# A change to a kernel

A Trainium2 kernel in raw Bass. Each change is traced through the code before it is run; then its result is given, and at the end why.

## The inputs

The reference program's inputs, by name, type and shape:

~~~text
L0_attn_x: float32 [16, 256, 128]
L0_attn_ln1_w: float32 [128]
L0_attn_ln1_b: float32 [128]
L0_attn_Wqk: float32 [32, 128]
L0_attn_bqk: float32 [32]
L0_attn_Wv: float32 [256, 128]
L0_attn_bv: float32 [256]
L0_attn_Wg: float32 [256, 128]
L0_attn_bg: float32 [256]
L0_attn_Wo: float32 [128, 256]
L0_attn_bo: float32 [128]
L0_attn_ln2_w: float32 [128]
L0_attn_ln2_b: float32 [128]
L0_attn_gamma: float32 [4, 32]
L0_attn_beta: float32 [4, 32]
L0_attn_pos_emb: float32 [65]
L0_ffn_Wr: float32 [128, 8]
L0_ffn_br: float32 [8]
L0_ffn_W1: float32 [8, 128, 512]
L0_ffn_b1: float32 [8, 512]
L0_ffn_g1: float32 [8, 512]
L0_ffn_be1: float32 [8, 512]
L0_ffn_W2: float32 [8, 512, 128]
L0_ffn_b2: float32 [8, 128]
L0_ffn_g2: float32 [8, 128]
L0_ffn_be2: float32 [8, 128]
L1_attn_Wd_q_w: float32 [128, 64]
L1_attn_Wd_q_b: float32 [64]
L1_attn_Wu_q_w: float32 [64, 128]
L1_attn_Wu_q_b: float32 [128]
L1_attn_Wq_r_w: float32 [64, 128]
L1_attn_Wq_r_b: float32 [128]
L1_attn_Wk_r_w: float32 [128, 128]
L1_attn_Wk_r_b: float32 [128]
L1_attn_Wd_kv_w: float32 [128, 64]
L1_attn_Wd_kv_b: float32 [64]
L1_attn_Wu_k_w: float32 [64, 128]
L1_attn_Wu_k_b: float32 [128]
L1_attn_Wu_v_w: float32 [64, 128]
L1_attn_Wu_v_b: float32 [128]
L1_attn_Wo_w: float32 [128, 128]
L1_attn_Wo_b: float32 [128]
L1_ffn_gate_w: float32 [8, 128]
L1_ffn_experts_gate_up: float32 [8, 352, 128]
L1_ffn_experts_down: float32 [8, 128, 176]
L1_ffn_shared_gate_w: float32 [352, 128]
L1_ffn_shared_up_w: float32 [352, 128]
L1_ffn_shared_down_w: float32 [128, 352]
L1_ffn_shared_expert_gate_w: float32 [1, 128]
~~~

## The kernel

This version passes the check below. Parts that the changes do not touch are left out, as marked.

~~~python
from collections import namedtuple
from contextlib import ExitStack
import numpy as np
import concourse.bass as bass
from concourse import mybir
F32 = mybir.dt.float32
F32R = mybir.dt.float32r
U32 = mybir.dt.uint32
I32 = mybir.dt.int32
ALU = mybir.AluOpType
ACT = mybir.ActivationFunctionType
AX = mybir.AxisListType
P = 128
B, S, D = 16, 256, 128
NT = B * S // P
# ... lines 16 to 19 left out
F = 512
# ... lines 21 to 27 left out
        self.sem, self.base = sem, 0
    def at(self, n):
        return n + self.base
# ... lines 31 to 41 left out
class Space:
    def __init__(self, tensor, at=0):
        self.tensor, self.at = tensor, at
    def take(self, parts, *shape):
        n = int(np.prod(shape))
        ap = self.tensor[0:parts, self.at:self.at + n]
        self.at += n
        assert self.at <= self.tensor.shape[1]
        names = "abcd"[:len(shape)]
        if len(shape) > 1:
            ap = ap.rearrange(f"p ({' '.join(names)}) -> p {' '.join(names)}", **dict(zip(names, shape)))
        return ap
# ... lines 54 to 67 left out
    per = 6 if twice else 2
# ... lines 69 to 90 left out
        ins = dve.tensor_scalar(xn[:, j, 0:width], p.X[:, g * n + j, 0:width], p.ln_mv[:, j, 0:1],
                                r[:, j:j + 1], ALU.subtract, ALU.mult)
    ins.then_inc(p.ln_free.sem, 1)
def x_transpose(pe, p, g, xn, bank, n=TG):
    pe.wait_ge(p.ln_free.sem, p.ln_free.at(g + 1))
    for j in range(n):
        ins = pe.transpose(bank[:, j * P:(j + 1) * P], xn[:, j, :], p.ident)
# ... lines 98 to 112 left out
        ins = pe.matmul(out, p.xl[:, par, c], wh, start=False, stop=True)
    ins.then_inc(p.lg.sem, 1)
def router_exp(act, p, g):
    act.wait_ge(p.rt1.sem, p.rt1.at(10 * g + 6))
    act.activation(p.rt_e[:], p.rt_d[:], ACT.Exp).then_inc(p.rte.sem, 1)
# ... lines 118 to 151 left out
REGION = B * S + P
# ... lines 153 to 161 left out
        ins = pe.transpose(p.bk[6][:, j * P:(j + 1) * P], xn[:, par, j, :], p.ident)
# ... lines 163 to 165 left out
        ins = pe.matmul(p.bk[4][:, j * NL:j * NL + n_log], p.xT[:, j * P:(j + 1) * P], p.wr_f[:, 0:n_log],
                        start=True, stop=True)
# ... lines 168 to 172 left out
    pe.matmul(out, p.before, m, start=True, stop=False)
# ... lines 174 to 181 left out
def route_exp_act(act, p, g):
    act.wait_ge(p.route_top.sem, p.route_top.at(10 * g + 6))
    act.activation(p.rt_e[:], p.rt_d[:], ACT.Exp).then_inc(p.route_e.sem, 1)
def route_stats_dve(dve, p, g, par, first=False):
    if not first:
# ... lines 187 to 199 left out
def route_apply_dve(dve, p, g, par, xn, width, first=False):
    if not first:
# ... lines 202 to 204 left out
        ins = dve.tensor_scalar(xn[:, par, j, 0:width], p.X[:, g * TG + j, 0:width], p.route_mv[:, par, j, 0:1],
                                p.route_r[:, par, j:j + 1], ALU.subtract, ALU.mult)
# ... lines 207 to 336 left out
    for par in range(2):
# ... lines 338 to 350 left out
    for row in rows:
        sp.dma_start(p.xs[bass.ds(row, P), :], p.zeros[:]).then_inc(p.zeroed.sem, 16)
def tiles_load_sp(sp, p, k, par, first=False):
    rows = [sp.value_load(p.tile_row[0:1, bass.ds(k * TG + j, 1)], min_val=0, max_val=XS_ROWS - P) for j in range(TG)]
    if first:
# ... lines 356 to 360 left out
    for j, row in enumerate(rows):
# ... lines 362 to 391 left out
        ins = pe.transpose(p.bk[6][:, j * P:(j + 1) * P], p.slots[:, par, j, :], p.ident)
# ... lines 393 to 402 left out
def moe_t2(pe, p, k, j, first):
    pe.wait_ge(p.act_r.sem, p.act_r.at(4 * k + j + 1))
    if not first or j >= 2:
        pe.wait_ge(p.act_t.sem, p.act_t.at(4 * k + j - 1))
    for c in range(FC):
        ins = pe.transpose(p.bk[2 + j % 2][:, c * P:(c + 1) * P], p.r[:, j, c * P:(c + 1) * P], p.ident)
# ... lines 409 to 412 left out
        ins = pe.matmul(p.bk[4 + par][:, j * P:(j + 1) * P], p.rT[:, j % 2, c * P:(c + 1) * P],
                        p.w2c[:, bass.ds((e * FC + c) * D, D)], start=(c == 0), stop=(c == FC - 1))
    ins.then_inc(p.outl.sem, 1)
def moe_pe_unit(pe, p, k, par, first=False, ahead=True, last=False):
    word = unit_word(pe, p, k)
    for j in range(TG):
        moe_t2(pe, p, k, j, first and par == 0)
        if j == 0 and not (first and par == 0):
            moe_t3(pe, p, k - 1, expert_of(word, 0), 1 - par, TG - 1)
        if j == 1 and not first:
# ... lines 423 to 433 left out
def moe_experts_pe(pe, p):
# ... lines 435 to 440 left out
    for k in range(2):
        moe_pe_unit(pe, p, k, k, first=True)
# ... lines 443 to 453 left out
def moe_act_unit(act, p, k, par, ahead=True, last=False):
# ... lines 455 to 486 left out
def moe_b(dve, p, k, par, first=False):
# ... lines 488 to 490 left out
    if not first:
# ... lines 492 to 512 left out
def moe_dve_unit(dve, p, k, par, ahead=True):
# ... lines 514 to 518 left out
def moe_experts_dve(dve, p):
# ... lines 520 to 526 left out
    moe_b(dve, p, 0, 0, first=True)
# ... lines 528 to 530 left out
    moe_b(dve, p, 1, 1, first=True)
# ... lines 532 to 551 left out
def moe_u(eng, p, k, par, passed, done, first=False):
    word = unit_word(eng, p, k)
    eng.wait_ge(p.dve_c.sem, p.dve_c.at(NC * k + NC))
    if not first:
        eng.wait_ge(p.ystored[par].sem, p.ystored[par].at(8 * (k - par)))
    for n, table in enumerate((p.g2b, p.be2b)):
# ... lines 558 to 564 left out
def moe_pool_unit(pool, p, k, par, first=False):
    moe_r(pool, p, k, par)
    moe_u(pool, p, k - 2, par, p.pool_passed, p.pl_u, first)
    moe_g(pool, p, k - 1, 1 - par)
def moe_experts_pool(pool, p):
# ... lines 570 to 572 left out
    for k in range(2, 4):
        moe_pool_unit(pool, p, k, k % 2, first=True)
# ... lines 575 to 580 left out
def moe_pe_group(pe, p, g, par, weights, last=False):
# ... lines 582 to 611 left out
def moe_dve_group(dve, p, g, par, weights, first=False, ahead=2):
# ... lines 613 to 615 left out
    if ahead >= 1:
        route_apply_dve(dve, p, g + 1, 1 - par, p.xn, P - 1, first)
# ... lines 618 to 624 left out
def moe_dve(dve, p, weights, prepare):
# ... lines 626 to 633 left out
    moe_dve_group(dve, p, 0, 0, weights, first=True)
# ... lines 635 to 649 left out
def moe_pool_group(pool, p, g, par, ahead=True):
# ... lines 651 to 704 left out
        ins = pe.matmul(p.bk[0][:, 0:D], p.ones_f[:], p.w2c[:, bass.ds((e * FC + c) * D, D)],
                        start=(c == 0), stop=(c == FC - 1))
# ... lines 707 to 709 left out
        ins = pe.matmul(p.bk[2][:, 0:D], p.be1s[:, c * P:(c + 1) * P], p.sc[:, bass.ds((e * FC + c) * D, D)],
                        start=(c == 0), stop=(c == FC - 1))
# ... lines 712 to 725 left out
    for w_h, w_l, bank, done, freed in ((p.wgh, p.wgl, p.bk[c % 2], p.gt_rows, p.silu_d),
                                        (p.wuh, p.wul, p.bk[2 + c % 2], p.up_rows, p.hid_d)):
# ... lines 728 to 741 left out
        ins = pe.transpose(p.bk[6][:, j * P:(j + 1) * P], f32(p.gw[:, j, :]), p.ident)
# ... lines 743 to 747 left out
    bank = p.bk[4 if routed else 5]
# ... lines 749 to 753 left out
        ins = pe.matmul(bank[:, j * P:(j + 1) * P], p.hT[0:m, c % HRING, j * P:(j + 1) * P],
                        p.wd[0:m, c * D:(c + 1) * D], start=(c in (0, NRC) and j == 0),
                        stop=(c in (NRC - 1, NCH - 1)), skip_group_check=True)
# ... lines 757 to 800 left out
def router_shared_exp(act, p, g):
    act.activation(p.rt_g[:], p.rt_l[:, :, E], ACT.Exp, scale=-1.0).then_inc(p.rtg.sem, 1)
# ... lines 803 to 928 left out
NB2 = 2
NQ = 2 * QK
def ga_project_pe(pe, p, b):
    pe.wait_ge(p.ga_xc.sem, p.ga_xc.at(b + 1))
    pe.wait_ge(p.ga_qk.sem, p.ga_qk.at(b))
    pe.matmul(p.bk[0][:, S:2 * S], p.ga_w[:, 0:2 * NQ], p.ga_xa[:], start=True, stop=True).then_inc(p.ga_qkp.sem, 1)
# ... lines 935 to 949 left out
        ins = pe.transpose(p.bk[7][:, q * P:(q + 1) * P], p.ga_g[:, q // 2, (q % 2) * P:(q % 2 + 1) * P], p.ident)
# ... lines 951 to 959 left out
def ga_warm_pe(pe, p, n):
    for _ in range(n):
        pe.matmul(p.bk[5][:, 0:S], p.w1h[:, 0:P], p.w1h[:, 0:S], start=True, stop=True)
def ga_pe_element(pe, p, b, par, behind=True, last=False):
# ... lines 964 to 967 left out
    for t in range(NB2):
        c = slice(t * P, (t + 1) * P)
        ins = pe.matmul(p.bk[4][:, S + t * P:S + (t + 1) * P], rp[0:QK, 1, c], rp[0:QK, 0, c], start=True, stop=True)
# ... lines 971 to 975 left out
        ins = pe.transpose(p.bk[6][:, t * NQ:(t + 1) * NQ], rp[:, 1, t * P:(t + 1) * P], p.ident[0:NQ, 0:NQ])
# ... lines 977 to 989 left out
        ins = pe.matmul(p.bk[4][0:NQ, 0:H], p.ga_k[:, t * NQ:(t + 1) * NQ], vg[:, t, 0:H],
                        start=(t == 0), stop=(t == NB2 - 1))
# ... lines 992 to 1003 left out
        ins = pe.matmul(o, rp[QK:NQ, 0, c], p.ga_s[QK:NQ, :], start=False, stop=True)
# ... lines 1005 to 1018 left out
def ga_x_act(act, p, b):
    act.wait_ge(p.xt.sem, p.xt.at(b + 1))
    act.wait_ge(p.ga_vgp.sem, p.ga_vgp.at(NB2 * b))
    act.activation(p.ga_xa[:], p.bk[0][:, 0:S], ACT.Copy).then_inc(p.ga_xc.sem, 1)
def ga_silu_act(act, p, b, par):
    act.wait_ge(p.ga_qkp.sem, p.ga_qkp.at(b + 1))
    act.wait_ge(p.ga_hd.sem, p.ga_hd.at(b))
    act.activation(p.ga_q[:], p.bk[0][:, S:2 * S], ACT.Silu).then_inc(p.ga_qk.sem, 1)
# ... lines 1027 to 1034 left out
def ga_act_element(act, p, b, par, behind=True, last=False):
# ... lines 1036 to 1042 left out
    act.activation(p.ga_s, p.bk[4][0:NQ, 0:H], ACT.Copy, scale=1.0 / S).then_inc(p.ga_kv.sem, 1)
# ... lines 1044 to 1056 left out
def ga_heads_dve(dve, p, b):
    dve.wait_ge(p.ga_qk.sem, p.ga_qk.at(b + 1))
    dve.wait_ge(p.ga_sw.sem, p.ga_sw.at(b))
    dve.tensor_tensor(p.ga_h[:], p.ga_q[:].unsqueeze(1).to_broadcast([P, 2, S]), p.ga_rt[:], ALU.mult)\
# ... lines 1061 to 1065 left out
def ga_moments_dve(dve, p, b):
    dve.wait_ge(p.ga_wop.sem, p.ga_wop.at(b + 1))
    dve.wait_ge(p.ga_x.sem, p.ga_x.at(NB2 * b))
    dve.tensor_tensor(p.ga_yy, p.bk[7][:, 0:S].rearrange("p (t d) -> p t d", t=NB2),
# ... lines 1070 to 1089 left out
def ga_dve_element(dve, p, b, par, behind=2, last=False, more=True, group=None):
    dve.wait_ge(p.ga_scp.sem, p.ga_scp.at(b + 1))
    dve.scalar_tensor_tensor(out=p.ga_a1, in0=p.bk[4][:, S:2 * S].rearrange("p (t k) -> p t k", t=NB2),
# ... lines 1093 to 1104 left out
    if more:
# ... lines 1106 to 1112 left out
    if more:
# ... lines 1114 to 1116 left out
def ga_dve_pair(dve, p, i, first=False, last=False):
    ga_dve_element(dve, p, 2 * i, 0, behind=0 if first else 2, more=not last, group=None if last else i + 1)
    ga_dve_element(dve, p, 2 * i + 1, 1, behind=1 if first else 2, last=last, more=not last)
def ga_dve(dve, p):
    combine_dve(dve, p, 0, p.ga_taken)
    dve.wait_ge(p.comb.sem, p.comb.at(TOP * TG))
    ln_stats(dve, p, 0, NB2)
    ln_apply(dve, p, 0, p.xn[:, 0], P - 1, NB2, True)
    ln_stats(dve, p, 1, NB2)
    ga_heads_dve(dve, p, 0)
    ga_turned_dve(dve, p, 0, 0)
    ln_apply(dve, p, 1, p.xn[:, 0], P - 1, NB2, True)
    ga_dve_pair(dve, p, 0, first=True)
    with dve.Fori(1, B // 2 - 1) as i:
        ga_dve_pair(dve, p, i)
    ga_dve_pair(dve, p, B // 2 - 1, last=True)
    ga_residual_dve(dve, p, B - 2)
    ga_moments_dve(dve, p, B - 1)
    ga_residual_dve(dve, p, B - 1)
def ga_out_pool(pool, p, b):
    pool.wait_ge(p.ga_y.sem, p.ga_y.at(5 * b + 5))
    pool.tensor_tensor(p.ga_ve, p.ga_mv[:, :, 1], p.eps8[:, 0:NB2], ALU.add).then_inc(p.ga_rs.sem, 1)
    pool.wait_ge(p.ga_rs.sem, p.ga_rs.at(2 * b + 1))
    pool.tensor_tensor(p.ga_sc, p.ga_ve, p.neg_half[:, 0:NB2], ALU.pow).then_inc(p.ga_rs.sem, 1)
    x = p.X[:, bass.ds(b * NB2, NB2), :]
    pool.tensor_tensor(x, x, p.ga_b2[:].unsqueeze(1).to_broadcast([P, NB2, D]), ALU.add).then_inc(p.ga_px.sem, 1)
def ga_pool_pair(pool, p, i, first=False, ahead=True, more=True):
    if ahead:
        combine_rows_pool(pool, p, i + 2)
    for k in range(TOP):
        if more:
            ln_scale(pool, p, 2 * i + k + 2, NB2, True)
        if ahead:
            combine_pool(pool, p, i + 2, p.ga_taken, k)
        if not (first and k == 0):
            ga_out_pool(pool, p, 2 * i + k - 1)
def ga_pool(pool, p):
    combine_begin_pool(pool, p, p.ga_taken)
    ln_scale(pool, p, 0, NB2, True)
    ln_scale(pool, p, 1, NB2, True)
    combine_group_pool(pool, p, 1, p.ga_taken)
    ga_pool_pair(pool, p, 0, first=True)
    with pool.Fori(1, NG - 2) as i:
        ga_pool_pair(pool, p, i)
    ga_pool_pair(pool, p, NG - 2, ahead=False)
    ga_pool_pair(pool, p, NG - 1, ahead=False, more=False)
    ga_out_pool(pool, p, B - 1)
def ga_bias_pool(pool, p):
    pool.wait_ge(p.dma_ga.sem, p.dma_ga.at(p.nga))
    pool.tensor_tensor(p.ga_bias[:], p.ga_bias[:], p.ga_mask[:], ALU.add).then_inc(p.gab.sem, 1)
def ga_weights_pe(pe, p):
    pe.wait_ge(p.dma_ga.sem, p.dma_ga.at(p.nga))
    for n, c in enumerate((slice(0, 2 * NQ), slice(2 * NQ, NW))):
        out = p.bk[n][:, 0:c.stop - c.start]
        pe.matmul(out, p.ga_ln_b[:], p.ga_w[:, c], start=True, stop=False)
        ins = pe.matmul(out, p.e_last[:], p.ga_brow[:, c], start=False, stop=True)
    ins.then_inc(p.gaw.sem, 1)
    pe.wait_ge(p.gar.sem, p.gar.at(4))
    pe.matmul(p.bk[3][0:NQ, :], p.ga_fold[:], flat(p.ga_h[:]), start=True, stop=True).then_inc(p.gar.sem, 1)
    pe.wait_ge(p.gaw.sem, p.gaw.at(6))
    pe.wait_ge(p.gar.sem, p.gar.at(6))
def ga_weights_dve(dve, p):
    dve.wait_ge(p.dma_ga.sem, p.dma_ga.at(p.nga))
    dve.wait_ge(p.gaw.sem, p.gaw.at(1))
    dve.tensor_scalar(p.ga_w[:], p.ga_w[:], p.ga_ln_w[:, 0:1], None, ALU.mult).then_inc(p.gaw.sem, 1)
    dve.tensor_scalar(p.ga_last[:], p.ga_last[:], p.ga_ln_w[:, 1:2], None, ALU.mult).then_inc(p.gaw.sem, 1)
    dve.wait_ge(p.gaw.sem, p.gaw.at(3))
    dve.tensor_tensor(p.ga_w[:], p.ga_w[:], p.ga_last[:], ALU.subtract).then_inc(p.gaw.sem, 1)
    dve.wait_ge(p.gaw.sem, p.gaw.at(4))
    dve.tensor_tensor(p.ga_w[:, 0:2 * NQ], p.ga_w[:, 0:2 * NQ], p.bk[0][:, 0:2 * NQ], ALU.add).then_inc(p.gaw.sem, 1)
    dve.tensor_tensor(p.ga_w[:, 2 * NQ:], p.ga_w[:, 2 * NQ:], p.bk[1][:], ALU.add).then_inc(p.gaw.sem, 1)
    for n in range(2):
        dve.tensor_scalar(p.ga_h[:, n, :], p.ga_trig[:], p.ga_gb[:, 2 * n + 1:2 * n + 2], None, ALU.mult)\
           .then_inc(p.gar.sem, 1)
        dve.tensor_scalar(p.ga_rt[:, n, :], p.ga_trig[:], p.ga_gb[:, 2 * n:2 * n + 1], None, ALU.mult)\
           .then_inc(p.gar.sem, 1)
    dve.wait_ge(p.gar.sem, p.gar.at(5))
    dve.tensor_copy(flat(p.ga_rb[:]), p.bk[3][0:NQ, :]).then_inc(p.gar.sem, 1)
    dve.wait_ge(p.gar.sem, p.gar.at(6))
NH, HD = 16, 8
HR = 32
HQ = P // HR
NHQ = NH // HQ
NPROD = 3 * HD
LATENT = 64
ATT_SCALE = 1.0 / float(np.sqrt(NH + 2 * LATENT))
# ... lines 1203 to 1209 stand in the diff
    x_transpose(pe, p, b, p.xn[:, 0], p.bk[0], NB2)
def at_latent_pe(pe, p, b):
    pe.wait_ge(p.at_xc.sem, p.at_xc.at(b + 1))
    pe.matmul(p.bk[0][:, S:2 * S], p.at_w[:, 0:P], p.at_xa, start=True, stop=True).then_inc(p.at_ctp.sem, 1)
def at_kr_pe(pe, p, b):
    pe.wait_ge(p.at_ct.sem, p.at_ct.at(b + 1))
    for t in range(NB2):
        c = slice(t * P, (t + 1) * P)
        ins = pe.matmul(p.bk[0][:, c], p.at_xa[:, c], p.at_w[:, P:2 * P], start=True, stop=True)
    ins.then_inc(p.at_krp.sem, 1)
def at_project_pe(pe, p, b):
    pe.wait_ge(p.at_mx.sem, p.at_mx.at(NH * b))
    for n in range(2):
        r = slice(n * LATENT, (n + 1) * LATENT)
        for t in range(NB2):
            ins = pe.matmul(p.bk[1 + n][:, 2 * t * D:2 * (t + 1) * D], p.at_c[r, t * P:(t + 1) * P], p.at_u[r, :],
                            start=True, stop=True)
        ins.then_inc(p.at_prp.sem, 1)
def at_turn_pe(pe, p, t, which, bank):
    for q in range(NHQ):
        src = p.at_sk[:, which, t, q * HQ:(q + 1) * HQ, :].rearrange("p h r -> p (h r)")
        ins = pe.transpose(bank[:, q * P:(q + 1) * P], src, p.ident)
    return ins
def at_keys_pe(pe, p, b):
    pe.wait_ge(p.at_q.sem, p.at_q.at(NS1 * (b + 1)))
    pe.wait_ge(p.at_hc.sem, p.at_hc.at(2 * b + 2))
    for t in range(NB2):
        at_turn_pe(pe, p, t, 1, p.bk[1 + t]).then_inc(p.at_ktp.sem, 1)
def at_queries_pe(pe, p, b):
    for t in range(NB2):
        pe.wait_ge(p.at_kt.sem, p.at_kt.at(NB2 * b + t + 1))
        at_turn_pe(pe, p, t, 0, p.bk[1 + t]).then_inc(p.at_qtp.sem, 1)
def at_maxima_rows_pe(pe, p, b, half):
    pe.wait_ge(p.at_nm.sem, p.at_nm.at(4 * b + 2 * half + 2))
    bank = p.bk[HALF_BANKS[half]]
    for q in range(NHQ // 2):
        for t in range(NB2):
            src = p.at_sk[:, 0, t, half * NH // 2 + q * HQ:half * NH // 2 + (q + 1) * HQ, :].rearrange("p h r -> p (h r)")
            ins = pe.transpose(bank[:, q * S + t * P:q * S + (t + 1) * P], src, p.ident)
    ins.then_inc(p.at_q2p.sem, 1)
def searched(f):
    half, f = divmod(f, NH // 2)
    t, m = divmod(f, HQ)
    return t, half * HQ + m
def head_rows(h, n):
    return slice(HR * (h % HQ), HR * (h % HQ) + n)
def at_search_pe(pe, p, b, par, f):
    t, pair = searched(f)
    if f == 0:
        pe.wait_ge(p.at_qt.sem, p.at_qt.at(NB2 * b + NB2))
    if f >= 3:
        pe.wait_ge(p.at_mx.sem, p.at_mx.at(NH * b + f - 2))
    for n in range(2):
        h = pair % HQ + HQ * (2 * (pair // HQ) + n)
        r = head_rows(h, NPROD)
        ins = pe.matmul(p.bk[SEARCH_BANKS[f % 3]][:, n * S:(n + 1) * S], p.at_qT[r, h // HQ, t * P:(t + 1) * P],
                        p.at_kT[par][r, h // HQ, :], start=True, stop=True)
    ins.then_inc(p.at_s1.sem, 1)
def at_scores_pe(pe, p, b, par, h):
    if h % (NH // 2) == 0:
# ... lines 1270 to 1287 stand in the diff
    if not isinstance(b, int) or b >= 1:
        pe.wait_ge(p.at_x.sem, p.at_x.at(b))
    pe.wait_ge(p.at_op.sem, p.at_op.at(2 * b + 2))
    for t in range(NB2):
        for q in range(NHQ):
            ins = pe.transpose(p.bk[OUT_BANKS[t]][:, q * P:(q + 1) * P], p.at_o[:, q, t * P:(t + 1) * P], p.ident)
    ins.then_inc(p.at_otp.sem, 1)
def at_out_back_pe(pe, p, b):
    pe.wait_ge(p.at_on.sem, p.at_on.at(4 * b + 4))
    for t in range(NB2):
        ins = pe.transpose(p.bk[6][:, t * P:(t + 1) * P], p.at_n[:, t, :], p.ident)
    ins.then_inc(p.at_tp.sem, 1)
def at_out_pe(pe, p, b):
    pe.wait_ge(p.at_ot.sem, p.at_ot.at(b + 1))
    for t in range(NB2):
        ins = pe.matmul(p.bk[6][:, S + t * P:S + (t + 1) * P], p.at_t[:, t * P:(t + 1) * P], p.at_wo, start=True, stop=True)
    ins.then_inc(p.at_wp.sem, 1)
def at_pe_element(pe, p, b, par, behind=True, ahead=2):
# ... lines 1306 to 1313 stand in the diff
        if behind:
            if h == 2:
                at_out_turn_pe(pe, p, b - 1)
            elif h == 6:
                at_out_back_pe(pe, p, b - 1)
            elif h == 8:
                at_out_pe(pe, p, b - 1)
        if ahead >= 1:
            if h == 3:
                at_keys_pe(pe, p, b + 1)
            elif h == 5:
                at_queries_pe(pe, p, b + 1)
            if 7 <= h < NH - 1:
                for f in range(2 * (h - 7), 2 * (h - 6)):
                    at_search_pe(pe, p, b + 1, 1 - par, f)
            if h == 12:
                at_maxima_rows_pe(pe, p, b + 1, 0)
        if ahead >= 2:
            if h == 4:
                pe.wait_ge(p.at_q2.sem, p.at_q2.at(2 * b + 2))
                at_x_pe(pe, p, b + 2)
            elif h == 7:
                at_latent_pe(pe, p, b + 2)
            elif h == 9:
                at_kr_pe(pe, p, b + 2)
            elif h == NH + LAG - 1:
                at_project_pe(pe, p, b + 2)
def at_pe(pe, p):
    for b in range(2):
        at_x_pe(pe, p, b)
        at_latent_pe(pe, p, b)
        at_kr_pe(pe, p, b)
        if b == 0:
            pe.wait_ge(p.at_init.sem, p.at_init.at(5))
            at_project_pe(pe, p, 0)
            at_keys_pe(pe, p, 0)
            at_queries_pe(pe, p, 0)
    for f in range(NH):
        at_search_pe(pe, p, 0, 0, f)
    at_project_pe(pe, p, 1)
    at_maxima_rows_pe(pe, p, 0, 0)
    at_pe_element(pe, p, 0, 0, behind=False)
    at_pe_element(pe, p, 1, 1)
    with pe.Fori(1, B // 2 - 1) as i:
        at_pe_element(pe, p, 2 * i, 0)
        at_pe_element(pe, p, 2 * i + 1, 1)
    at_pe_element(pe, p, B - 2, 0, ahead=1)
    at_pe_element(pe, p, B - 1, 1, ahead=0)
    at_out_turn_pe(pe, p, B - 1)
    at_out_back_pe(pe, p, B - 1)
    at_out_pe(pe, p, B - 1)
def at_x_act(act, p, b):
    act.wait_ge(p.xt.sem, p.xt.at(b + 1))
    act.wait_ge(p.at_krp.sem, p.at_krp.at(b))
    act.activation(p.at_xa, p.bk[0][:, 0:S], ACT.Copy).then_inc(p.at_xc.sem, 1)
def at_latent_act(act, p, b):
    act.wait_ge(p.at_ctp.sem, p.at_ctp.at(b + 1))
    act.wait_ge(p.at_prp.sem, p.at_prp.at(2 * b))
    act.activation(p.at_c, p.bk[0][:, S:2 * S], ACT.Copy).then_inc(p.at_ct.sem, 1)
def at_kr_act(act, p, b):
    act.wait_ge(p.at_krp.sem, p.at_krp.at(b + 1))
    act.wait_ge(p.at_q.sem, p.at_q.at(NS1 * b))
    act.activation(p.at_r[:, 1], p.bk[0][:, 0:S].rearrange("p (t d) -> p t d", t=NB2), ACT.Copy)\
       .then_inc(p.at_kr.sem, 1)
def at_parts_act(act, p, b):
    act.wait_ge(p.at_q.sem, p.at_q.at(NS1 * b + 10))
    for which, c in ((0, HD), (1, 2 * HD)):
        act.activation(p.at_sk_r[:, which, :, :, c:c + HD], p.at_sk[:, which, :, :, 0:HD], ACT.Copy)\
           .then_inc(p.at_hc.sem, 1)
def at_turned_act(act, src, dst, t):
    return act.activation(dst[:, :, t * P:(t + 1) * P], src[:].rearrange("p (q t) -> p q t", q=NHQ), ACT.Copy)
def at_keys_act(act, p, b, par):
    for t in range(NB2):
        act.wait_ge(p.at_ktp.sem, p.at_ktp.at(NB2 * b + t + 1))
        at_turned_act(act, p.bk[1 + t], p.at_kT[par], t).then_inc(p.at_kt.sem, 1)
def at_queries_act(act, p, b):
    for t in range(NB2):
        act.wait_ge(p.at_qtp.sem, p.at_qtp.at(NB2 * b + t + 1))
        at_turned_act(act, p.bk[1 + t], p.at_qT, t).then_inc(p.at_qt.sem, 1)
def at_maxima_rows_act(act, p, b, half):
    act.wait_ge(p.at_q2p.sem, p.at_q2p.at(2 * b + half + 1))
    act.activation(flat(p.at_qT2[:, half * NHQ // 2:(half + 1) * NHQ // 2, :]), p.bk[HALF_BANKS[half]][:], ACT.Copy)\
       .then_inc(p.at_q2.sem, 1)
def at_heads_out_act(act, p, b, half):
    act.wait_ge(p.at_av.sem, p.at_av.at(NH * b + 8 * half + 8))
    act.activation(flat(p.at_o[:, 2 * half:2 * half + 2, :]), p.bk[7][:], ACT.Copy).then_inc(p.at_op.sem, 1)
def at_out_act(act, p, b):
    act.wait_ge(p.at_tp.sem, p.at_tp.at(b + 1))
    act.activation(p.at_t, p.bk[6][:, 0:S], ACT.Copy).then_inc(p.at_ot.sem, 1)
# ... lines 1403 to 1411 stand in the diff
            at_heads_out_act(act, p, b, 0)
        if ahead >= 1:
            if h == 2:
                at_parts_act(act, p, b + 1)
            elif h == 4:
                at_keys_act(act, p, b + 1, 1 - par)
            elif h == 6:
                at_queries_act(act, p, b + 1)
            elif h == 12:
                at_maxima_rows_act(act, p, b + 1, 0)
        if ahead >= 2:
            if h == 5:
                at_x_act(act, p, b + 2)
            elif h == 8:
                at_latent_act(act, p, b + 2)
            elif h == 10:
                at_kr_act(act, p, b + 2)
        if behind and h == 7:
            at_out_act(act, p, b - 1)
    at_heads_out_act(act, p, b, 1)
def at_act(act, p):
    for b in range(2):
        at_x_act(act, p, b)
        at_latent_act(act, p, b)
        at_kr_act(act, p, b)
        if b == 0:
            act.wait_ge(p.at_init.sem, p.at_init.at(5))
            at_parts_act(act, p, 0)
            at_keys_act(act, p, 0, 0)
            at_queries_act(act, p, 0)
    at_maxima_rows_act(act, p, 0, 0)
    at_act_element(act, p, 0, 0, behind=False)
    at_act_element(act, p, 1, 1)
    with act.Fori(1, B // 2 - 1) as i:
        at_act_element(act, p, 2 * i, 0)
        at_act_element(act, p, 2 * i + 1, 1)
    at_act_element(act, p, B - 2, 0, ahead=1)
    at_act_element(act, p, B - 1, 1, ahead=0)
    at_out_act(act, p, B - 1)
def at_project_dve(dve, p, b, par):
    n = NS1 * b
    heads = "p t (h d) -> p t h d"
    for m, dst in ((0, p.at_r[:, 0]), (1, p.at_s[:, 0]), (2, p.at_s[:, 1]), (3, p.at_v[:, par, :, :, 0:HD])):
        dve.wait_ge(p.at_prp.sem, p.at_prp.at(2 * b + m // 2 + 1))
        src = p.bk[1 + m // 2][:].rearrange("p (t d) -> p t d", t=NB2)[:, :, (m % 2) * D:(m % 2 + 1) * D]
        bias = p.at_b[:, m * D:(m + 1) * D].unsqueeze(1).to_broadcast([P, NB2, D])
        if m == 3:
            src, bias = src.rearrange(heads, d=HD), bias.rearrange(heads, d=HD)
        dve.tensor_tensor(dst, src, bias, ALU.add).then_inc(p.at_q.sem, 1)
    dve.wait_ge(p.at_kr.sem, p.at_kr.at(b + 1))
    dve.wait_ge(p.at_q.sem, p.at_q.at(n + 4))
    r, t1, t2 = (x.rearrange("p w t d -> p w (t d)") for x in (p.at_r, p.at_t1, p.at_t2))
    pairs = "p w (i two) -> p w i two"
    rp, tp = r.rearrange(pairs, two=2), t2.rearrange(pairs, two=2)
    dve.tensor_tensor(t1, r, p.at_cos.unsqueeze(1).to_broadcast([P, 2, S]), ALU.mult).then_inc(p.at_q.sem, 1)
    for k in range(2):
        sin = p.at_sin[:, k, :].unsqueeze(1).to_broadcast([P, 2, S // 2])
        dve.tensor_tensor(tp[:, :, :, k], rp[:, :, :, 1 - k], sin, ALU.mult).then_inc(p.at_q.sem, 1)
    dve.wait_ge(p.at_q.sem, p.at_q.at(n + 7))
    dve.tensor_tensor(t1, t1, t2, ALU.add).then_inc(p.at_q.sem, 1)
    dve.wait_ge(p.at_q.sem, p.at_q.at(n + 8))
    dve.tensor_tensor(t1, t1, p.at_s.rearrange("p w t d -> p w (t d)"), ALU.add).then_inc(p.at_q.sem, 1)
def at_parts_dve(dve, p, b):
    n = NS1 * b
    dve.wait_ge(p.at_q.sem, p.at_q.at(n + 9))
    dve.wait_ge(p.at_q2p.sem, p.at_q2p.at(2 * b))
    qk = p.at_t1.rearrange("p w t (h d) -> p w t h d", d=HD)
    dve.tensor_copy(p.at_sk_r.rearrange("p w t h r -> p (w t h) r")[:, :, 0:HD],
                    p.at_t1.rearrange("p w t (h d) -> p (w t h) d", d=HD)).then_inc(p.at_q.sem, 1)
    dve.wait_ge(p.at_q.sem, p.at_q.at(n + 10))
    for which, c in ((0, 2 * HD), (1, HD)):
        dve.tensor_tensor(p.at_sk_r[:, which, :, :, c:c + HD], qk[:, which], p.at_sk[:, which, :, :, 0:HD],
                          ALU.subtract).then_inc(p.at_q.sem, 1)
def at_search_dve(dve, p, b, f):
    t, pair = searched(f)
    q = 2 * (pair // HQ)
    dve.wait_ge(p.at_s1.sem, p.at_s1.at(NH * b + f + 1))
    dve.tensor_reduce(p.at_m[:, t, :].rearrange("p (q r) -> p q r", r=HQ)[:, q:q + 2, pair % HQ],
                      p.bk[SEARCH_BANKS[f % 3]][:].rearrange("p (h k) -> p h k", h=2), AX.X, ALU.max, negate=True)\
       .then_inc(p.at_mx.sem, 1)
def at_maxima_rows_dve(dve, p, b, half):
    h = slice(half * NH // 2, (half + 1) * NH // 2)
    dve.wait_ge(p.at_mx.sem, p.at_mx.at(NH * b + (half + 1) * NH // 2))
    dve.tensor_copy(p.at_sk_r[:, 0, :, h, NPROD], p.at_m[:, :, h]).then_inc(p.at_nm.sem, 1)
    dve.wait_ge(p.at_nm.sem, p.at_nm.at(4 * b + 2 * half + 1))
    dve.tensor_tensor(p.at_sk_r[:, 0, :, h, NPROD + 1], p.at_m[:, :, h], p.at_sk[:, 0, :, h, NPROD], ALU.subtract)\
       .then_inc(p.at_nm.sem, 1)
def at_searches_dve(dve, p, b, fs):
    for f in fs:
        at_search_dve(dve, p, b, f)
        if f % (NH // 2) == NH // 2 - 1:
            at_maxima_rows_dve(dve, p, b, f // (NH // 2))
def at_norm_dve(dve, p, b):
    dve.wait_ge(p.at_otp.sem, p.at_otp.at(b + 1))
    for t in range(NB2):
        o = p.bk[OUT_BANKS[t]][:].rearrange("p (h r) -> p h r", r=HR)
        dve.reciprocal(p.at_rc[:, t, :], o[:, :, HD]).then_inc(p.at_on.sem, 1)
    dve.wait_ge(p.at_on.sem, p.at_on.at(4 * b + 2))
    for t in range(NB2):
        o = p.bk[OUT_BANKS[t]][:].rearrange("p (h r) -> p h r", r=HR)
        dve.tensor_tensor(p.at_n[:, t, :].rearrange("p (h d) -> p h d", d=HD), o[:, :, 0:HD],
                          p.at_rc[:, t, :].unsqueeze(2).to_broadcast([P, NH, HD]), ALU.mult).then_inc(p.at_on.sem, 1)
# ... lines 1514 to 1516 left out
def at_out_dve(dve, p, b):
# ... lines 1518 to 1520 left out
    dve.tensor_tensor(x, x, p.bk[6][:, S:2 * S].rearrange("p (t d) -> p t d", t=NB2), ALU.add).then_inc(p.at_x.sem, 1)
def at_dve_element(dve, p, b, par, behind=True, ahead=2, stats=True):
# ... lines 1523 to 1535 left out
    if ahead >= 1:
        at_searches_dve(dve, p, b + 1, range(2, NH))
    if ahead >= 2:
        at_project_dve(dve, p, b + 2, par)
def at_dve(dve, p):
# ... lines 1541 to 1547 left out
    at_searches_dve(dve, p, 0, range(NH))
# ... lines 1549 to 1561 left out
def at_pool(pool, p):
    pool.memset(p.at_sk[:], 0.0).then_inc(p.at_init.sem, 1)
    pool.memset(p.at_v[:], 0.0).then_inc(p.at_init.sem, 1)
    pool.wait_ge(p.at_init.sem, p.at_init.at(2))
    pool.memset(p.at_sk[:, 1, :, :, NPROD:NPROD + 2], 1.0).then_inc(p.at_init.sem, 1)
    for par in range(2):
        pool.memset(p.at_v[:, par, :, :, HD], 1.0).then_inc(p.at_init.sem, 1)
# ... lines 1569 to 1583 left out
USES = {
# ... lines 1585 to 1587 left out
    "gau": dict(_COMB, ln_free=B, ln_stat=2 * NT, ln_rs=6 * B, xt=B, ln_both=B, ga_xc=B, ga_qk=B, ga_qkp=B, ga_vg=2 * B,
                ga_vgp=2 * B, ga_hd=B, ga_sw=B, ga_rp=B, ga_lk=B, ga_lkp=B, ga_scp=B, ga_at=2 * B, ga_kv=B,
                ga_kvp=B, ga_o=B, ga_op=B, ga_ot=B, ga_otp=B, ga_y=5 * B, ga_wop=B, ga_rs=2 * B, ga_yn=NB2 * B, ga_px=B, ga_x=NB2 * B),
    "mla": dict(ln_free=B, ln_stat=2 * NT, ln_rs=2 * B, xt=B, at_xc=B, at_ctp=B, at_ct=B, at_krp=B, at_kr=B,
                at_prp=2 * B, at_q=NS1 * B, at_hc=2 * B, at_ktp=2 * B, at_kt=2 * B, at_qtp=2 * B, at_qt=2 * B,
                at_s1=NH * B, at_mx=NH * B, at_nm=4 * B, at_q2p=2 * B, at_q2=2 * B, at_s2=NH * B, at_ex=NH * B,
                at_av=NH * B, at_op=2 * B, at_otp=B, at_on=4 * B, at_tp=B, at_ot=B, at_wp=B, at_x1=B, at_x=B,
                at_init=5),
    "swiglu": dict(_PREP, **_COMB, gt_rows=NCH * NG, up_rows=NCH * NG, silu_d=NCH * NG, hid_d=NCH * NG, rtg=NG, rt3=2 * NG,
                   r_d=NG, r_add=NG, sh_d=NG, sh_add=TG * NG, spread=NRC * NG, mul_d=NRC * NG, gw_d=2 * NG, gwt=NG, wt_d=NG),
}
PHASES = ["moe", "gau", "moe", "swiglu", "mla", "swiglu"]
LOADS = ["xload0", "xload", "dma_tables", "dma_first", "dma_rest", "dma_norm", "dma_sw", "dma_ga", "dma_at", "dma_spread"]
ONCE = ["const", "tail0", "wrouter", "wts", "wcopy", "wlast", "wshift", "wpe", "wsw", "gab", "gaw", "gar", "atw", "phase_end", "stored",
        "pe_passed", "dve_passed", "pool_passed", "sel_r", "gw_zero"]
NW = 2 * NQ + 2 * H
TABLES = dict(ident=P, before=P, iota8=E, region0=E, tile0=NT, upto8=E * E, iota72=SLOT_TILES, places=2 * TG,
              neg_but_last=1, wr_f=E, wr_last=E, g1=E * FC, be1=E * FC)
TENSORS = {
    "X": ([P, NT, D], F32),
    "w1h": ([P, E * F], F32R), "w1l": ([P, E * F], F32R), "w2c": ([P, E * F], F32),
    "sa": ([P, E * F], F32), "sb_": ([P, E * F], F32), "sc": ([P, E * F], F32),
    "c2b": ([P, E * D], F32), "g2b": ([P, E * D], F32),
    "be2b": ([P, E * D], F32),
    "tables": ([P, sum(TABLES.values())], F32), "ones_f": ([P, P], F32), "ones_1": ([P, P], F32),
    "neg_half": ([P, 8], F32), "eps8": ([P, 8], F32), "zeros": ([P, D], F32),
    "ln_st": ([P, TG, 6], F32), "ln_mv": ([P, TG, 2], F32), "ln_ve": ([P, TG], F32), "ln_r": ([P, TG], F32),
    "ln_r2": ([P, TG], F32), "route_st": ([P, 2, TG, 6], F32),
    "route_mv": ([P, 2, TG, 2], F32), "route_ve": ([P, 2, TG], F32), "route_r": ([P, 2, TG], F32), "xn": ([P, 2, TG, D], F32), "xf": ([P, TG, D], F32),
    "xh": ([P, 2, W], F32R), "xl": ([P, 2, W], F32R),
    "rt_l": ([P, TG, NL], F32), "rt_m": ([P, TG, 8], F32), "rt_i": ([P, TG, 8], U32), "rt_d": ([P, TG, E], F32),
    "rt_e": ([P, TG, E], F32), "rt_s0": ([P, TG, E], F32), "rt_s1": ([P, TG, E], F32), "rt_z": ([P, TG], F32),
    "rt_r": ([P, TG], F32), "rt_g": ([P, TG], F32),
    "rt_q": ([P, TG, E], F32), "rt_c": ([P, E], F32), "rt_t": ([P, TOP, TG, E], F32), "chosen": ([P, TG, E], F32),
    "counts": ([P, E], F32), "sel": ([P, TOP, NT, E], F32), "row": ([P, TOP, NT], F32), "weight": ([P, NT, TOP], F32),
    "send_row": ([P, 2, TOP, TG], U32), "take_row": ([P, TOP, TG], U32), "out_row": ([P, TOP, NT], U32),
    "en": ([P, E], F32), "e_gt": ([P, E, NT], F32), "e_zero": ([P, E], F32), "e_nt": ([P, E], F32),
    "e_upto": ([P, E, E], F32), "e_skip": ([P, E], F32), "e_cum": ([P, E], F32), "e_first": ([P, E], F32),
    "e_move": ([P, E], F32), "zero_row": ([P, E], I32),
    "t_ex": ([P, SLOT_TILES], F32), "t_exw": ([P, SLOT_TILES + 2 * TG], F32),
    "t_row": ([P, SLOT_TILES], F32), "tile_row": ([P, SLOT_TILES], I32), "t_pack": ([P, 2, UNITS, TG], F32),
    "t_word": ([P, 2, UNITS], F32), "word": ([P, UNITS], I32),
    "c_row": ([P, TOP * NT], F32),
    "gate1": ([P, 2, TG, E1], F32),
    "st1": ([P, 2, TG, 6], F32), "mv1": ([P, 2, TG, 2], F32), "rs1": ([P, 2, TG], F32), "ve1": ([P, 2, TG], F32),
    "st2": ([P, TG, 6], F32), "mv2": ([P, 2, TG, 2], F32), "ve2": ([P, TG], F32), "rs2": ([P, 2, TG], F32),
    "wgh": ([P, ROWS], F32R), "wgl": ([P, ROWS], F32R), "wuh": ([P, ROWS], F32R), "wul": ([P, ROWS], F32R),
    "wd": ([P, DOWN], F32), "wT": ([P, W], F32R), "wr1_f": ([P, NL], F32), "wr1h": ([P, NL], F32R), "wr1l": ([P, NL], F32R),
    "ga_w": ([P, NW], F32), "ga_last": ([P, NW], F32), "ga_ln_w": ([P, 2], F32), "ga_ln_b": ([P, P], F32),
    "ga_brow": ([1, NW], F32), "e_last": ([1, P], F32), "ga_gb": ([P, 4], F32), "ga_trig": ([P, S], F32),
    "ga_rt": ([P, 2, S], F32), "ga_rb": ([NQ, 2, S], F32), "ga_fold": ([P, NQ], F32), "ga_wo": ([P, 2 * D], F32), "ga_bo": ([P, D], F32),
    "ga_w2": ([P, D], F32), "ga_b2": ([P, D], F32), "ga_bias": ([P, P], F32), "ga_mask": ([P, P], F32),
}
def named(what, **parts):
    return namedtuple(what, parts)(**parts)
def work_space(t):
    at = Space(t.tables)
    w = {n: at.take(P, cols) for n, cols in TABLES.items()}
    at = Space(t.sb_)
    w.update(r=at.take(P, TG, F), rT=at.take(P, 2, F), y=at.take(P, 2, TG, D))
    at = Space(t.sc)
    w.update(yo=at.take(P, 2, TG, D), slots=at.take(P, 2, TG, D), t_ge=at.take(P, SLOT_TILES, E),
             t_skip=at.take(P, SLOT_TILES, E), c_move=at.take(P, TOP * NT, E), xT=flat(t.xf[:]), be1s=t.wd[:, 0:F], w1_last=t.sb_[0:1, :],
             c2s=t.sc[:].rearrange("p (e f) -> p e f", f=F)[:, :, 0:D],
             ga_taken=(flat(t.xf[:]), t.sel[:].rearrange("p k t e -> p (k t e)")))
    at = Space(t.sb_, 2 * W)
    w.update(sw_taken=(at.take(P, W), at.take(P, W)))
    w.update(sel_e=t.w1l[:, 0:NRC * P], sel_raw=t.sa[:, 0:NRC * P], gw=t.xn[:, 1].bitcast(F32R))
    w.update(hT=Space(t.sc).take(P, HRING, W), sg=Space(t.sb_).take(P, 2, W))
    at = Space(t.sb_)
    w.update(ga_xa=at.take(P, S), ga_q=at.take(P, S), ga_h=at.take(P, 2, S), ga_r=at.take(NQ, 2, 2, S), ga_k=at.take(P, P), ga_s=at.take(NQ, H))
    at = Space(t.sc)
    w.update(ga_v=at.take(P, 2, NB2, 2 * H), ga_a1=at.take(P, NB2, P), ga_a=at.take(P, NB2, P),
             ga_g=at.take(P, NB2, H), ga_t=at.take(P, 4 * P))
    at = Space(t.sa, 2 * ROWS)
    w.update(ga_yy=at.take(P, NB2, D), ga_z=at.take(P, NB2, D), ga_st=at.take(P, NB2, 6), ga_mv=at.take(P, NB2, 2),
             ga_ve=at.take(P, NB2), ga_sc=at.take(P, NB2))
    at = Space(t.w2c)
    w.update(at_w=at.take(P, 2 * P), at_last=at.take(P, 2 * P), at_u=at.take(P, 2 * D), at_b=at.take(P, 4 * D),
             at_wo=at.take(P, D), at_bo=at.take(P, D), at_cos=at.take(P, S), at_sin=at.take(P, 2, S // 2))
# ... lines 1668 to 1674 stand in the diff
             at_s=at.take(P, 2, NB2, D), at_t1=at.take(P, 2, NB2, D))
    at = Space(t.sc)
    w.update(at_t2=at.take(P, 2, NB2, D), at_o=at.take(P, NHQ, S), at_n=at.take(P, NB2, D), at_t=at.take(P, S),
             at_m=at.take(P, NB2, NH), at_rc=at.take(P, NB2, NH))
    w.update(at_kT=[x[:].rearrange("p a (b s) -> p (a b) s", s=S) for x in (t.xh, t.xl)])
    return w
def load(sp, dst, src, sem):
    shape = list(dst.shape)
    sp.dma_start(dst, src if src.shape[0] == shape[0] else src.to_broadcast(shape)).then_inc(sem, 16)
def build(nc, io, phases=PHASES):
    with ExitStack() as ctx:
        tally = {n: Tally(ctx.enter_context(nc.semaphore(n)))
                 for n in LOADS + ONCE + sorted({n for uses in USES.values() for n in uses})}
        tensors = {n: ctx.enter_context(nc.sbuf_tensor("sb_" + n, shape, dt)) for n, (shape, dt) in TENSORS.items()}
        t = named("Tensors", **tensors)
        w = work_space(t)
        ga_loads = [(t.ga_w[:], "ga_raw"), (t.ga_last[:], "ga_last"), (t.ga_ln_w[:, 0:1], "ga_ln_w"),
                    (t.ga_ln_w[:, 1:2], "ga_ln_w_last"), (t.ga_ln_b[:], "ga_ln_b"), (t.ga_brow[:], "ga_brow"),
                    (t.e_last[:], "e_last"), (t.ga_gb[:], "ga_gb"), (t.ga_trig[:], "ga_trig"), (t.ga_fold[:], "ga_fold"),
                    (t.ga_wo[:], "ga_wo"), (t.ga_bo[:], "ga_bo"), (t.ga_w2[:], "ga_w2"),
                    (t.ga_b2[:], "ga_b2"), (t.ga_bias[:], "ga_bias"), (t.ga_mask[:], "ga_mask")]
        at_loads = [(w["at_w"], "at_w"), (w["at_last"], "at_last"), (w["at_u"], "at_u"), (w["at_b"], "at_b"),
                    (w["at_wo"], "at_wo"), (w["at_bo"], "at_bo"), (w["at_cos"], "at_cos"), (w["at_sin"], "at_sin")]
        scratch = {"xs": nc.dram_tensor("xs", (XS_ROWS, D), F32).ap(), "ys": nc.dram_tensor("ys", (SLOT_TILES * P, D), F32).ap()}
        pairs = {n: (tally[n + "_even"], tally[n + "_odd"]) for n in ("sent", "loaded", "ystored")}
        p = named("Program", phases=phases, tally=tally, nga=16 * len(ga_loads),
                  nat=16 * len(at_loads), bk=[ctx.enter_context(nc.psum_tensor(f"bk{i}", [P, 512], F32)) for i in range(8)],
                  **tally, **tensors, **scratch, **pairs, **w)
        block = ctx.enter_context(nc.Block())
        @block.sync
        def _(sp):
            sp.dma_start(p.tables[:], io["tables"]).then_inc(p.dma_tables.sem, 16)
            sp.dma_start(p.w1_last, io["w1_last"]).then_inc(p.dma_tables.sem, 16)
            first, rest = slice(0, F), slice(F, E * F)
            for c, sem in ((first, p.dma_first), (rest, p.dma_rest)):
                sp.dma_start(p.sa[:, c], io["w1"][:, c]).then_inc(sem.sem, 16)
                sp.dma_start(p.sc[:, c], io["w2"][:, c]).then_inc(sem.sem, 16)
            load(sp, p.c2b[:], io["b2"], p.dma_rest.sem)
            load(sp, p.g2b[:], io["g2"], p.dma_norm.sem)
            load(sp, p.be2b[:], io["be2"], p.dma_norm.sem)
            sp.wait_ge(p.const.sem, p.const.at(NCONST))
            for q in range(E):
                sp.dma_start(p.xs[E * REGION + q * P:E * REGION + (q + 1) * P, :], p.zeros[:]).then_inc(p.tail0.sem, 16)
            for dst, n in ga_loads:
                load(sp, dst, io[n], p.dma_ga.sem)
            sp.wait_ge(p.tail0.sem, p.tail0.at(16 * E))
            for n, phase in enumerate(p.phases):
                begin(sp, p, n)
                if "moe" not in p.phases[n:] and (n == 0 or p.phases[n - 1] == "moe"):
                    for dst, src in at_loads:
                        load(sp, dst, io[src], p.dma_at.sem)
                if phase == "swiglu" and phase not in p.phases[:n]:
                    sp.dma_start(p.sel_raw, io["w_e"]).then_inc(p.dma_spread.sem, 16)
                if phase == "moe":
                    moe_sp(sp, p)
                    if "moe" not in p.phases[:n]:
                        sp.wait_ge(p.wts.sem, p.wts.at(NWT * E))
                        sp.wait_ge(p.wcopy.sem, p.wcopy.at(3 * E))
                        sp.dma_start(p.sa[:, 0:2 * ROWS], io["w_gu"]).then_inc(p.dma_sw.sem, 16)
                        sp.dma_start(p.wr1_f[:], io["w_r1"]).then_inc(p.dma_sw.sem, 16)
                        sp.dma_start(p.wd[:], io["w_d"]).then_inc(p.dma_sw.sem, 16)
            sp.wait_ge(p.phase_end.sem, p.phase_end.at(ENGINES * len(p.phases)))
            out = io["out"].rearrange("(t p) d -> p t d", p=P)
            sp.dma_start(out, p.X[:]).then_inc(p.stored.sem, 16)
            sp.wait_ge(p.stored.sem, p.stored.at(16))
        @block.gpsimd
        def _(pool):
            pool.memset(p.neg_half[:], -0.5).then_inc(p.const.sem, 1)
            pool.memset(p.ones_f[:], 1.0 / F).then_inc(p.const.sem, 1)
            pool.memset(p.xn[:], 1.0).then_inc(p.const.sem, 1)
            pool.memset(p.eps8[:], EPS).then_inc(p.const.sem, 1)
            pool.memset(p.ones_1[:], 1.0).then_inc(p.const.sem, 1)
            pool.memset(p.zeros[:], 0.0).then_inc(p.const.sem, 1)
            pool.memset(p.t_exw[:], 0.0).then_inc(p.const.sem, 1)
            pool.wait_ge(p.const.sem, p.const.at(NCONST))
            for n, phase in enumerate(p.phases):
                begin(pool, p, n)
                if phase == "moe":
                    moe_pool(pool, p)
                elif phase == "gau":
# ... lines 1755 to 1764 left out
        def _(act):
# ... lines 1766 to 1780 left out
        def _(dve):
# ... lines 1782 to 1804 left out
        def _(pe):
# ... lines 1806 to 1861 left out
def gated_unit_layout(inp):
# ... lines 1863 to 1873 left out
    angle = np.arange(S, dtype=np.float32)[:, None] * freq[None]
# ... lines 1875 to 1879 left out
    same = (i[:, None] // GROUP) == (i[None] // GROUP)
# ... lines 1881 to 1891 left out
def latent_attention_layout(inp):
# ... lines 1893 to 1897 left out
    angle = np.arange(S, dtype=np.float32)[:, None] * theta[None]
# ... lines 1899 to 1907 left out
def layout(inputs):
    inp = {n: np.asarray(a) for n, a in inputs.items()}
    out = {"x": inp["L0_attn_x"].reshape(B * S, D)}
    for part in (first_mixture_layout, second_mixture_layout, gated_unit_layout, latent_attention_layout):
        out.update(part(inp))
    return {n: np.ascontiguousarray(a) for n, a in out.items()}
def kernel(**inputs):
# ... lines 1915 to 1919 left out
    io["out"] = nc.dram_tensor("out", (B * S, D), F32, kind="ExternalOutput").ap()
    build(nc, io)
    r = run_bass_kernel_spmd(nc, [arrays], core_ids=[0])
    return r.results[0]["out"].reshape(B, S, D)
~~~

## The check

Each version is built for the chip and then run in the instruction-level simulator with its race detector on. The run must end, and the outputs must be finite and agree with the reference within bounds. A version can fail by a data race, a semaphore race, a deadlock, NaN or inf, wrong values, a read of memory that it has not written, or a refusal by the build. The simulator fills memory that was never written with NaN and refuses most reads of bytes that still belong to an earlier tile.

## Change 1, to the kernel above

~~~diff
--- before.py
+++ after.py
@@ -1203,7 +1203,8 @@
 SEARCH_BANKS = (1, 2, 5)
 HALF_BANKS = (6, 0)
 OUT_BANKS = (5, 6)
-LAG = 2
+LAG = 3
+ERING = 8
 NS1 = 12
 def at_x_pe(pe, p, b):
     pe.wait_ge(p.at_kr.sem, p.at_kr.at(b))
@@ -1270,18 +1271,20 @@
         pe.wait_ge(p.at_q2.sem, p.at_q2.at(2 * b + 2 * h // NH + 1))
     if h >= 2:
         pe.wait_ge(p.at_ex.sem, p.at_ex.at(NH * b + h - 1))
-    r = head_rows(h, NPROD + 2)
-    for t in range(NB2):
-        ins = pe.matmul(p.bk[3 + h % 2][:, t * S:(t + 1) * S], p.at_kT[par][r, h // HQ, t * P:(t + 1) * P],
-                        p.at_qT2[r, h // HQ, :], start=True, stop=True)
+    first, t = h - h % 2, h % 2
+    for n in range(2):
+        r, q = head_rows(first + n, NPROD + 2), (first + n) // HQ
+        ins = pe.matmul(p.bk[3 + h % 2][:, n * S:(n + 1) * S], p.at_kT[par][r, q, t * P:(t + 1) * P],
+                        p.at_qT2[r, q, :], start=True, stop=True)
     ins.then_inc(p.at_s2.sem, 1)
 def at_values_pe(pe, p, b, par, a):
-    pe.wait_ge(p.at_ex.sem, p.at_ex.at(NH * b + a + 1))
+    first, n = a - a % 2, a % 2
+    pe.wait_ge(p.at_ex.sem, p.at_ex.at(NH * b + first + 2))
     if a % 8 == 0:
         pe.wait_ge(p.at_op.sem, p.at_op.at(2 * b + a // 8))
     o = p.bk[7][HR * (a % HQ):HR * (a % HQ + 1), (a // HQ) % 2 * S:((a // HQ) % 2 + 1) * S]
     for t in range(NB2):
-        ins = pe.matmul(o, p.at_v[:, par, t, a, :], p.at_e[:, a % 4, t * S:(t + 1) * S],
+        ins = pe.matmul(o, p.at_v[:, par, t, a, :], p.at_e[(first + t) % ERING][:, n * S:(n + 1) * S],
                         start=(t == 0), stop=(t == NB2 - 1))
     ins.then_inc(p.at_av.sem, 1)
 def at_out_turn_pe(pe, p, b):
@@ -1306,8 +1309,9 @@
     for h in range(NH + LAG):
         if h < NH:
             at_scores_pe(pe, p, b, par, h)
-        if h >= LAG:
-            at_values_pe(pe, p, b, par, h - LAG)
+        if h >= LAG and h % 2:
+            for a in range(h - LAG, h - LAG + 2):
+                at_values_pe(pe, p, b, par, a)
         if h == 1:
             pe.wait_ge(p.at_kr.sem, p.at_kr.at(b + min(ahead, 1) + 1))
             at_maxima_rows_pe(pe, p, b, 1)
@@ -1403,9 +1407,9 @@
 def at_act_element(act, p, b, par, behind=True, ahead=2):
     for h in range(NH):
         act.wait_ge(p.at_s2.sem, p.at_s2.at(NH * b + h + 1))
-        if h >= 4:
-            act.wait_ge(p.at_av.sem, p.at_av.at(NH * b + h - 3))
-        act.activation(p.at_e[:, h % 4, :], p.bk[3 + h % 2][:], ACT.Exp, scale=ATT_SCALE).then_inc(p.at_ex.sem, 1)
+        if h >= ERING:
+            act.wait_ge(p.at_av.sem, p.at_av.at(NH * b + h - h % 2 - ERING + 2))
+        act.activation(p.at_e[h % ERING], p.bk[3 + h % 2][:], ACT.Exp, scale=ATT_SCALE).then_inc(p.at_ex.sem, 1)
         if h == 1:
             at_maxima_rows_act(act, p, b, 1)
         if h == 7 + LAG:
@@ -1668,7 +1672,11 @@
     at = Space(t.w1h)
     w.update(at_qT=at.take(P, NHQ, S), at_qT2=at.take(P, NHQ, S))
     at = Space(t.sa)
-    w.update(at_e=at.take(P, 4, NB2 * S), at_sk=at.take(P, 2, NB2, NH, HR))
+    probs = [at.take(P, NB2 * S) for _ in range(4)]
+    w.update(at_sk=at.take(P, 2, NB2, NH, HR))
+    for more in (Space(t.g2b), Space(t.be2b)):
+        probs += [more.take(P, NB2 * S) for _ in range(2)]
+    w.update(at_e=probs)
     w.update(at_sk_r=w["at_sk"].bitcast(F32R))
     at = Space(t.sb_)
     w.update(at_v=at.take(P, 2, NB2, NH, HR), at_xa=at.take(P, S), at_c=at.take(P, S), at_r=at.take(P, 2, NB2, D),
~~~

### Trace

1. The diff, hunk by hunk.
 - Constants: `LAG` goes from 2 to 3, and `ERING = 8` is new.
 - `at_scores_pe`: one step now covers key tile `t = h % 2` of heads `first` and `first + 1`, in bank 3 or 4, with a row slice per head. It reads `at_kT` and `at_qT2` and increments `at_s2`.
 - `at_values_pe`: waits `at_ex` at `first + 2` and reads half of `at_e[(first + t) % ERING]` into bank 7.
 - `at_pe_element`: two values calls at each odd step from 3 on.
 - `at_act_element`: the ring is 8 deep with a new `at_av` wait, and `7 + LAG` is now 10.
 - `work_space`: `at_e` becomes a list of 8 views, four in `sa`, two in `g2b`, two in `be2b`.

2. Is the new storage legal? `probs` takes 4 x 512 = 2048 floats of `sa`, as `at_e` did before, so `at_sk` keeps its offset. `g2b` and `be2b` are `[P, E * D]`. The loads and tables point to E = 8 (`iota8=E`), so each holds 1024 floats, exactly two views of 512. `take` asserts the end. No SBUF is added. Exp writes each view whole before it is read.

3. Does another user still need `g2b` or `be2b`? `moe_u` reads both through `for n, table in enumerate((p.g2b, p.be2b))`. `PHASES` puts the last "moe" at index 2 and "mla" at index 4, with "gau" and "swiglu" printed without a use of the tables. Their loads increment `dma_norm` long before. The body of `begin` is left out, though `phase_end` counts `ENGINES` increments per phase. The `sa`, `sb_` and `sc` reuse between phases rests on the same mechanism. Nothing printed points to a fault here.

4. Is the arithmetic right? For h = 0: first = 0, t = 0, and bank 3 receives scores of heads 0 and 1 for keys 0..127, each over 256 queries. Exp puts them in slot 0. For h = 1: t = 1, bank 4, keys 128..255, slot 1. Values for a = 1: first = 0, n = 1, reading slots 0 and 1 at columns 256..511 with `at_v[:, par, t, 1, :]`. Both key tiles of head 1 are summed with `start=(t == 0)`. At h = 15, heads 14 and 15 go in slot 7. The result is the same attention sum. Pairs never straddle the halves, so the `at_q2` wait at h = 0 and h = 8 still covers the queries read.

5. Does every values call occur? `range(NH + LAG)` is 0..18. Step 3 gives a = 0, 1; step 9 gives 6, 7; step 11 gives 8, 9; step 17 gives 14, 15. Step 18 issues no values and runs `at_project_pe`. That is sixteen `at_av` increments in order.

6. Is the ring reused too early? Exp 8 writes slot 0, whose readers are values 0 and 1, and waits `at_av` at 8 - 0 - 8 + 2 = 2. Exp 9 waits 2 as well; slot 1 has the same readers. Exp 15 waits 8, covering values 6 and 7. In the next element exps 0..7 have no `at_av` wait, but `at_heads_out_act(act, p, b, 1)` ends each element on `at_av` at NH*b + 16, before them on the same queue. The slots are free.

7. Can the waits cycle? PE step 9 waits `at_ex` 8, then `at_ct` from ACT step 8, which needs `at_ctp` from PE step 7. ACT step 10 needs `at_s2` 11 from PE step 10 and `at_av` 4, then heads-out needs `at_av` 8 from PE step 9. PE step 11 waits `at_ex` 10 and, for a = 8, `at_op` 2b + 1, which ACT step 10 supplies. ACT step 12 waits `at_av` 6. No cycle appears. Step 18 waits `at_mx`, whose last searches were issued at step 14.

8. Is bank 3 or 4 overwritten while ACT reads it? Scores at h wait `at_ex` for h - 1 increments, so exp h - 2 has finished. Bank 7 is guarded by `at_op` at a = 0 and a = 8, and heads-out waits for all eight values.

9. What about the two matmuls inside one scores step? `head_rows(h, n)` starts at `HR * (h % HQ)`. Before, both matmuls used one head, hence one row range: h = 1 gave rows 32..57 twice. Now h = 0 gives n = 0 rows 0..25 and n = 1 rows 32..57. Both write `p.bk[3]`, partitions 0..127, columns 0..255 and 256..511. At h = 2, heads 2 and 3 sit at rows 64..89 and 96..121. Every one of the sixteen steps has such a pair.

10. Does queue order make that pair safe? The operands lie in different 32-row groups of the array, K is 26, and so they are different row tiles. The Trainium skill (PSUM, Partial Sum Buffer) says different row tiles may not access one PSUM bank at the same time, that software must synchronise them, and that two such writes into one bank and quadrant raise `PSUM_COLLISION`. The TensorE page of the Trainium skill has matmuls on distinct row groups starting about 4 ns apart and running together. At 256 columns each, the overlap is nearly total. Disjoint columns do not help, since the conflict is by bank and quadrant. Between n = 0 and n = 1 there is no wait, and only the second matmul increments `at_s2`.

11. How do other printed places stand? `at_search_pe` picks `h = pair % HQ + HQ * (...)`, so both heads of a bank share `h % HQ`, one row range. `at_project_pe` uses rows 0..63 for bank 1 and 64..127 for bank 2. Neither puts two row tiles in one bank back to back. The values matmuls contract all 128 rows and differ only in column tile, so bank 7 is untouched by this concern. The scores pair is the new conflict.

12. Weighing. Storage, ring reuse, arithmetic and progress all close. The unordered pair in banks 3 and 4 does not, and it is met at the first scores step of the mla phase. The forecast is a PSUM bank conflict between the two scores matmuls, reported as a data race. The remaining doubt is whether the detector models row tiles on one engine.

Verdict before the run: it fails with a data race (chance of passing: 14 in 100).

### Result

The version failed with a data race.

~~~text
PsumBankConflict: PSUM bank conflict (core 0): PE WRITE(bk3) and the earlier PE WRITE(bk3) both use PSUM bank 3, partitions 0-31, and nothing orders them: the earlier instruction is PE instruction #3996 and engine PE is only synchronized with PE instructions through #3995. PSUM collision: two Tensor Engine matmuls from different row tiles (stationary operands at SBUF partitions 0 and 32, tiling mode 32x128) write the same PSUM bank quadrant (partitions 0-127 and 0-127) without ordering. The PE array runs different row tiles of one tiling mode concurrently; on trn2 this is NRT error 1004 (PSUM_COLLISION) at 4 or more fp32 columns per matmul and silently wrong sums at 1-2 columns.
Prior Instruction I-16537 :  PE Matmult wait:S[at_q2]>=1 out=[dt.float32@bk3_set:[[512, 128], [1, 256]]] in=[dt.float32r@sb_w1h_set+1024:[[4096, 26], [1, 256]], dt.float32r@sb_xh_set:[[1024, 26], [1, 128]]] start_tensor_calc=True stop_tensor_calc=True tile_size=(32, 128) tile_position=(0, 0) 
Current Instruction I-16538 :  PE Matmult out=[dt.float32@bk3_set+256:[[512, 128], [1, 256]]] in=[dt.float32r@sb_w1h_set+132096:[[4096, 26], [1, 256]], dt.float32r@sb_xh_set+32768:[[1024, 26], [1, 128]]] start_tensor_calc=True stop_tensor_calc=True tile_size=(32, 128) tile_position=(32, 0)  update:S[at_s2]++1
~~~

## Trying a fix

Steps 9 and 10 found it: I-16537 (rows from 0) and I-16538 (rows from 32) both write `bk3`, unordered. A repair must pair heads sharing `h % HQ`, as `at_search_pe` does, and give `at_values_pe` the same order. No other printed place repeats the slip.

~~~diff
--- before.py
+++ after.py
@@ -1253,4 +1253,7 @@
     t, m = divmod(f, HQ)
     return t, half * HQ + m
+def head_at(i):
+    pair, n = divmod(i, 2)
+    return pair % HQ + HQ * (2 * (pair // HQ) + n)
 def head_rows(h, n):
     return slice(HR * (h % HQ), HR * (h % HQ) + n)
@@ -1274,5 +1277,6 @@
     first, t = h - h % 2, h % 2
     for n in range(2):
-        r, q = head_rows(first + n, NPROD + 2), (first + n) // HQ
+        head = head_at(first + n)
+        r, q = head_rows(head, NPROD + 2), head // HQ
         ins = pe.matmul(p.bk[3 + h % 2][:, n * S:(n + 1) * S], p.at_kT[par][r, q, t * P:(t + 1) * P],
                         p.at_qT2[r, q, :], start=True, stop=True)
@@ -1283,7 +1287,8 @@
     if a % 8 == 0:
         pe.wait_ge(p.at_op.sem, p.at_op.at(2 * b + a // 8))
-    o = p.bk[7][HR * (a % HQ):HR * (a % HQ + 1), (a // HQ) % 2 * S:((a // HQ) % 2 + 1) * S]
-    for t in range(NB2):
-        ins = pe.matmul(o, p.at_v[:, par, t, a, :], p.at_e[(first + t) % ERING][:, n * S:(n + 1) * S],
+    h = head_at(a)
+    o = p.bk[7][HR * (h % HQ):HR * (h % HQ + 1), (h // HQ) % 2 * S:((h // HQ) % 2 + 1) * S]
+    for t in range(NB2):
+        ins = pe.matmul(o, p.at_v[:, par, t, h, :], p.at_e[(first + t) % ERING][:, n * S:(n + 1) * S],
                         start=(t == 0), stop=(t == NB2 - 1))
     ins.then_inc(p.at_av.sem, 1)
~~~

Positions 0 to 7 become heads 0, 4, 1, 5, 2, 6, 3, 7, and the second half likewise from 8. Each scores step then stays in one row tile, and successive uses of a bank are ordered through `at_ex`. The halves and all counts stay. The new risk is a head taken with another head's values or output place; both now come from `head_at(a)`. A later fault in the longer ring may still show, though its waits close. Chance of passing: 88 in 100.

The patched version passed the check.

The run confirms that pairing heads in one row tile removes the conflict, and that scores, values and output places still agree under `head_at`; the patched version was not run on a chip. This cures the fault and keeps the eight-slot ring, the longer lag and the two-head steps. It gives up the overlap of two row tiles within a step. The try says that a repair must pair heads sharing `h % HQ`, which is too strict: separate banks for the two matmuls, or a wait between them, would also remove the conflict. The printed code shows no other place to mend.

## Why change 1 failed

The deciding rule, from the PSUM page of the Trainium skill, is that software must keep different row tiles out of one bank at the same time; queue order between TensorE writes does not do that. Before the change, `r` was computed once per call, so its two writes shared a row tile, and `at_ex` ordered the next use of the bank. A chip would be harmed: at 256 columns the result is error 1004.

The trace in hindsight. Step 9 decided it by setting the row groups against the bank, and step 10 supplied the rule and the missing wait. The first result settles the doubt in step 12 about whether the detector models row tiles on one engine. Step 3 leaned on the left-out body of `begin`. The failing run stopped at this conflict, so it could not test steps 6 and 7. The patched version ran to the end with the same ring, lag and waits, which agrees with both steps and with the storage in steps 2 and 3.

To carry over. When a change regroups small-K matmuls so that several write one PSUM bank, compare the start partitions of their operands: different row tiles of one tiling mode that write the same partition quadrant of a bank need different banks, or a wait or an explicit drain between them, even with disjoint columns on one queue. Grouping matmuls that share a row tile also avoids the conflict, if every consumer follows the same order.
